# A change to a kernel

A Trainium2 kernel in Tile for eight cores. Each change is traced through the code before it is run; then its result is given, and at the end why.

## The inputs

From the reference program:

~~~python
kernel_name = 'mk_conv_seq_d2_conv_nchw512_r2_df1198'
~~~

The reference program's inputs, by name, type and shape, before any split over the cores:

~~~text
x: bfloat16 [4, 256, 32, 32]
L0_conv_wq: bfloat16 [256, 256]
L0_conv_wk: bfloat16 [256, 256]
L0_conv_wv: bfloat16 [256, 256]
L0_conv_dw_kernel: bfloat16 [768, 1, 5, 5]
L0_conv_pw_kernel: bfloat16 [768, 8, 1, 1]
L0_conv_proj_kernel: bfloat16 [256, 512, 1, 1]
L0_conv_bn_gamma: bfloat16 [256]
L0_conv_bn_beta: bfloat16 [256]
L0_conv_bn_mean: bfloat16 [256]
L0_conv_bn_var: bfloat16 [256]
L1_conv_f_w: bfloat16 [256, 256]
L1_conv_f_b: bfloat16 [256]
L1_conv_g_w: bfloat16 [256, 256]
L1_conv_g_b: bfloat16 [256]
L1_conv_h_w: bfloat16 [256, 256]
L1_conv_h_b: bfloat16 [256]
L1_conv_o_w: bfloat16 [256, 256]
L1_conv_o_b: bfloat16 [256]
~~~

## The kernel

This version passes the check below.

~~~python
import ml_dtypes
import numpy as np
from concourse import bass, mybir
from concourse.kernels.custom_comms.operand import DstId, remote_transfer
from concourse.libnrt import PhysicalAddress, get_dma_mask_from_physical, logical_to_physical_core_id
BF = mybir.dt.bfloat16
F32 = mybir.dt.float32
AF = mybir.ActivationFunctionType
ALU = mybir.AluOpType
AX = mybir.AxisListType
POOL = mybir.EngineType.Pool
G8 = [list(range(8))]
BN_EPS = 1e-5
NORM_EPS = 1e-5
ATT_EPS = 1e-15
NT = 8
NG = 4
def input_shard_spec():
    return {
        "x": (("core_a", "core_b"), None, None, None),
        "L0_conv_wk": ("hbm", None),
        "L0_conv_dw_kernel": ("hbm", None, None, None),
        "L0_conv_pw_kernel": ("hbm", None, None, None),
    }
def phys(arm, rank):
    lg = arm.logical - arm.logical % 8 + rank
    return logical_to_physical_core_id(lg, arm.node_id_4, trn_type="TRN2")
def route(arm, rank):
    ph = phys(arm, rank)
    return PhysicalAddress.from_phys(ph), get_dma_mask_from_physical(phys(arm, arm.logical % 8), ph)
def mask_to_zero(arm, rank):
    return get_dma_mask_from_physical(phys(arm, rank), phys(arm, 0))
def halves(mask):
    es = [1 << e for e in range(16) if mask >> e & 1]
    return [sum(es[:len(es) // 2]), sum(es[len(es) // 2:])]
def first_engines(mask, n):
    es = [e for e in range(16) if mask >> e & 1][:n]
    return sum(1 << e for e in es)
def const_table():
    p = np.arange(128)
    ident = np.eye(128)
    mask8 = (p[:, None] // 8 == p[None, :] // 8)
    fold = (p[:, None] % 32 == np.arange(32)[None, :])
    mask32 = ((p[:, None] % 32) // 8 == np.arange(32)[None, :] // 8)
    e = np.arange(33)
    maskb = (p[:, None, None] // 32 == np.arange(4)[None, :, None]) & ((e[None, None, :] == 32) | ((p[:, None, None] % 32) // 8 == e[None, None, :] // 8))
    rep = (p[:, None] % 32 == p[None, :] % 32)
    c32 = np.arange(32)
    maskx = (p[:, None, None, None] // 32 == np.arange(4)[None, None, :, None]) & (
        c32[None, None, None, :] == 4 * np.arange(4)[None, :, None, None] + (p[:, None, None, None] % 32) // 8)
    expand = p[:, None] % 32 == p[None, :] // 8
    return np.concatenate([ident, mask8, fold, mask32, maskb.reshape(128, 132), rep, maskx.reshape(128, 512), expand], axis=1).astype(ml_dtypes.bfloat16)
def kernel(tc, ins, outs):
    nc = tc.nc
    pid = nc.partition_id()
    half = pid & 1
    with (
        tc.sbuf_pool(name="sb", bufs=1) as sb,
        tc.sbuf_pool(name="wk", bufs=2) as wkp,
        tc.psum_pool(name="ps", bufs=1) as ps,
        tc.manual_schedule(),
    ):
        body(tc, nc, pid, half, ins, outs[0], sb, wkp, ps)
def body(tc, nc, pid, half, ins, out, sb, wkp, ps):
    def T(shape, name, dt=BF):
        return sb.tile(shape, dt, name=name)
    def bank(i, shape=(128, 512), dt=F32):
        return ps.tile(list(shape), dt, name=f"bank{i}", offset=i * 2048)
    def banks2(i):
        return ps.tile([128, 2, 512], F32, name=f"banks{i}", offset=i * 2048)
    turn = {"d": 0, "b": 0}
    def D2():
        turn["d"] ^= 1
        return banks2(2 - 2 * turn["d"])
    def B1(shape=(128, 512), dt=F32):
        turn["b"] += 1
        return bank(4 + (turn["b"] - 1) % 4, shape, dt)
    mm = nc.tensor.matmul
    act = nc.scalar.activation
    V = nc.vector
    w5 = T([128, 5, 256], "w5")
    xs = T([128, 2, 1024], "xs")
    cst = T([128, 1220], "cst")
    dw = T([128, 3, 25], "dw")
    pw = T([128, 3, 8], "pw")
    tab = nc.inline_tensor(const_table(), name="ctab")
    xv = ins["x"][0].rearrange("(t p) h w -> p t (h w)", p=128)
    dwv = ins["L0_conv_dw_kernel"].rearrange("(h t d) o a b -> t h d (o a b)", t=3, d=8)
    pwv = ins["L0_conv_pw_kernel"].rearrange("(h t d) i a b -> t h d (i a b)", t=3, d=8)
    nc.sync.dma_start(out=w5[:, 0:2, :], in_=ins["L0_conv_wq"].rearrange("(s p) c -> p s c", p=128))
    nc.scalar.dma_start(out=cst[:, 0:288], in_=tab[:, 0:288])
    nc.gpsimd.dma_start(out=pw[:, 1, :], in_=pwv[1])
    nc.gpsimd.dma_start(out=dw[:, 1, :], in_=dwv[1])
    nc.sync.dma_start(out=w5[:, 2, :], in_=ins["L0_conv_wk"][:, :])
    nc.scalar.dma_start(out=w5[:, 3:5, :], in_=ins["L0_conv_wv"].rearrange("(s p) c -> p s c", p=128))
    nc.sync.dma_start(out=xs[:, :, 0:512], in_=xv[:, :, 0:512])
    nc.scalar.dma_start(out=xs[:, :, 512:1024], in_=xv[:, :, 512:1024])
    for t in (2, 0):
        nc.sync.dma_start(out=pw[:, t, :], in_=pwv[t])
        nc.sync.dma_start(out=dw[:, t, :], in_=dwv[t])
    nc.scalar.preload_act_table_set("natural_log_exp_and_others")
    nc.sync.dma_start(out=cst[:, 288:1220], in_=tab[:, 288:1220])
    wn = {}
    for k in ("f", "g", "h", "o"):
        wn[k] = T([128, 2, 256], "w_" + k)
        nc.sync.dma_start(out=wn[k][:], in_=ins[f"L1_conv_{k}_w"].rearrange("(t p) c -> p t c", p=128))
    projn = T([128, 2, 512], "projn")
    nc.sync.dma_start(out=projn[:], in_=ins["L0_conv_proj_kernel"].rearrange("(t p) k a b -> p t (k a b)", p=128))
    vec = {}
    for k in ("L0_conv_bn_var", "L0_conv_bn_gamma", "L0_conv_bn_mean", "L0_conv_bn_beta", "L1_conv_f_b", "L1_conv_h_b", "L1_conv_o_b"):
        vec[k] = T([128, 2], "v_" + k)
        nc.sync.dma_start(out=vec[k][:], in_=ins[k].rearrange("(t p) -> p t", p=128))
    ident = cst[:, 0:128]
    mask8 = cst[:, 128:256]
    fold = cst[:, 256:288]
    mask32 = cst[:, 288:320]
    maskb = cst[:, 320:452].rearrange("p (c m) -> p c m", m=33)
    rep = cst[:, 452:580]
    maskx = cst[:, 580:1092].rearrange("p (r m) -> p r m", r=4)
    expand = cst[:, 1092:1220]
    eps_bn = T([128, 1], "eps_bn", F32)
    eps_at = T([128, 1], "eps_at", F32)
    warm = T([128, 512], "warm")
    V.memset(warm[:], 0.0)
    V.memset(eps_bn[:], BN_EPS)
    V.memset(eps_at[:], ATT_EPS)
    pads = [T([128, 36, 2, 18], f"pad{t}") for t in range(3)]
    W = [T([128, 6, 6, 2, 2, 32], f"W{t}") for t in range(3)]
    VT = T([128, NT, 129], "VT")
    VTc = T([128, 8, 4, 33], "VTc")
    PO = nc.gpsimd
    def clear(t, e):
        e.memset(W[t][:, 5, :, 0, :, :], 0.0)
        e.memset(W[t][:, 0, :, 1, :, :], 0.0)
        e.memset(W[t][:, :, 5, :, 0, :], 0.0)
        e.memset(W[t][:, :, 0, :, 1, :], 0.0)
        e.memset(pads[t][:, 0:2, :, :], 0.0)
        e.memset(pads[t][:, 34:36, :, :], 0.0)
        e.memset(pads[t][:, :, :, 0:1], 0.0)
        e.memset(pads[t][:, :, :, 17:18], 0.0)
    clear(1, V)
    clear(2, PO)
    wps = B1()
    for _ in range(8):
        mm(wps[:], warm[:, 0:128], warm[:], start=True, stop=True)
    pwf = T([128, 3, 16, 8], "pwf")
    pwT = T([128, 3, 32], "pwT")
    def pointwise(ts):
        pwp = B1()
        for t in ts:
            V.tensor_tensor(
                pwf[:, t, :, :],
                pw[:, t, :].unsqueeze(1).to_broadcast([128, 16, 8]),
                mask8.rearrange("p (g c) -> p g c", c=8),
                ALU.mult,
            )
            mm(pwp[:, t * 32:(t + 1) * 32], pwf[:, t, :, :].rearrange("p g c -> p (g c)"), fold, start=True, stop=True)
        step = ts[1] - ts[0] if len(ts) > 1 else 1
        V.tensor_copy(pwT[:, ts[0]:ts[-1] + 1:step, :], pwp[:, 0:96].rearrange("p (t m) -> p t m", m=32)[:, ts[0]:ts[-1] + 1:step, :])
    def phase(t, py, px):
        return W[t][:, py:py + 5, px:px + 5, py, px, :]
    def taps(t, engs):
        V.tensor_tensor(
            phase(t, 0, 0),
            dw[:, t, :].rearrange("p (a b) -> p a b", b=5).unsqueeze(3).to_broadcast([128, 5, 5, 32]),
            pwT[:, t, :].unsqueeze(1).unsqueeze(1).to_broadcast([128, 5, 5, 32]),
            ALU.mult,
        )
        for i, e in enumerate(engs):
            dst = phase(t, (i + 1) // 2, (i + 1) % 2)
            if e == "a":
                act(dst, phase(t, 0, 0), AF.Copy)
            elif e == "v":
                V.tensor_copy(dst, phase(t, 0, 0))
            else:
                PO.tensor_copy(dst, phase(t, 0, 0))
    qr = T([128, 1024], "qr")
    def qkv(t, engs):
        for h in range(2):
            ps = B1()
            for ct in range(2):
                mm(ps[:], WT[:, ct, t, :], xs[:, ct, h * 512:(h + 1) * 512], start=ct == 0, stop=ct == 1)
            dst = pads[t][:, 2 + 16 * h:18 + 16 * h, :, 1:17]
            src = ps[:].rearrange("p (a x b) -> p a b x", x=16, b=2)
            if engs[h] == "a":
                act(dst, src, AF.Copy)
            else:
                V.tensor_copy(dst, src)
    def conv(t, acc, lo, hi):
        for k in range(lo, hi):
            iy, ix = divmod(k, 6)
            for r in range(4):
                mm(
                    acc[r // 2][:, r % 2, 0:256],
                    W[t][32 * r:32 * r + 32, iy, ix, :, :, :].rearrange("p a b m -> p (a b m)"),
                    pads[t][32 * r:32 * r + 32, iy:iy + 31:2, ix % 2, ix // 2:ix // 2 + 16],
                    start=k == 0,
                    stop=k == 35,
                )
    pointwise([1])
    taps(1, "vvp")
    clear(0, PO)
    PO.memset(VT[:, :, 128:129], 1.0)
    PO.memset(VTc[:, :, :, 32:33], 1.0)
    WT = T([128, 2, 3, 128], "WT")
    for ct in range(2):
        tp = B1((128, 1024), BF)
        for s in range(5):
            nc.tensor.transpose(tp[:, s * 128:(s + 1) * 128], w5[:, s, ct * 128:(ct + 1) * 128], ident)
        act(
            WT[:, ct, :, :].rearrange("p t (h d) -> p t h d", d=8),
            tp[:, bass.ds(half * 256, 384)].rearrange("p (h t d) -> p t h d", t=3, d=8),
            AF.Copy,
        )
    for _ in range(3):
        mm(wps[:], warm[:, 0:128], warm[:], start=True, stop=True)
    qkv(1, "av")
    qkv(2, "aa")
    qkv(0, "aa")
    kacc = [D2(), D2()]
    conv(1, kacc, 0, 18)
    pointwise([0, 2])
    taps(2, "pva")
    kk = T([128, 32, 2, 16], "kk")
    vv = T([128, 32, 2, 16], "vv")
    V.tensor_scalar(kk[:], pads[1][:, 2:34, :, 1:17], 0.0, None, ALU.max)
    V.tensor_copy(vv[:], pads[2][:, 2:34, :, 1:17])
    conv(1, kacc, 18, 36)
    for b in range(2):
        V.tensor_scalar(qr[:].rearrange("p (a x b) -> p a b x", x=16, b=2)[:, :, b, :], pads[0][:, 2:34, b, 1:17], 0.0, None, ALU.max)
    kc = T([128, 4, 256], "kc")
    act(kc[:, 0:2, :], kacc[0][:, :, 0:256], AF.Relu)
    V.tensor_scalar(kc[:, 2:4, :], kacc[1][:, :, 0:256], 0.0, None, ALU.max)
    KT = T([128, NT, 128], "KT")
    for dst, src in ((KT[:], kk), (VT[:, :, 0:128], vv)):
        tp = B1((128, 1024), BF)
        for nt in range(NT):
            nc.tensor.transpose(tp[:, nt * 128:(nt + 1) * 128], src[:, nt * 4:nt * 4 + 4, :, :].rearrange("p a b x -> p (a b x)"), ident)
        if src is kk:
            V.tensor_copy(dst, tp[:].rearrange("p (n m) -> p n m", m=128))
        else:
            act(dst, tp[:].rearrange("p (n m) -> p n m", m=128), AF.Copy)
    taps(0, "pva")
    vacc = [D2(), D2()]
    conv(2, vacc, 0, 12)
    sps = B1()
    for nt in range(NT):
        mm(sps[:, 0:129], KT[:, nt, :], VT[:, nt, :], start=nt == 0, stop=nt == NT - 1)
    Sm = T([128, 128], "Sm")
    Sk = T([128, 128], "Sk")
    ksum = T([128, 1], "ksum", F32)
    V.tensor_copy(ksum[:], sps[:, 128:129])
    V.tensor_tensor(Sm[:], sps[:, 0:128], mask8, ALU.mult)
    V.tensor_scalar(Sk[:], mask8, ksum[:], None, ALU.mult)
    conv(2, vacc, 12, 36)
    vc = T([128, 4, 256], "vc")
    act(vc[:, 0:2, :], vacc[0][:, :, 0:256], AF.Copy)
    V.tensor_copy(vc[:, 2:4, :], vacc[1][:, :, 0:256])
    raw_mine = T([128, 1024], "raw_mine")
    lnd = T([128, 1024], "lnd", F32)
    rden = T([128, 1024], "rden")
    nps = []
    for h in range(2):
        sl = slice(h * 512, (h + 1) * 512)
        dps = B1()
        mm(dps[:], Sk[:], qr[:, sl], start=True, stop=True)
        act(lnd[:, sl], dps[:], AF.Ln, bias=eps_at[:])
        act(rden[:, sl], lnd[:, sl], AF.Exp, scale=-1.0)
        nps.append(B1())
        mm(nps[h][:], Sm[:], qr[:, sl], start=True, stop=True)
        V.tensor_tensor(raw_mine[:, sl], nps[h][:], rden[:, sl], ALU.mult)
    def tokens(src, evac):
        tp = B1((128, 1024), BF)
        for r in range(4):
            for j in range(2):
                i = 2 * r + j
                nc.tensor.transpose(tp[:, i * 128:(i + 1) * 128], src[:, r, j * 128:(j + 1) * 128], ident)
        evac(tp)
    KTc = T([128, 8, 128], "KTc")
    tokens(kc, lambda tp: V.tensor_copy(KTc[:].rearrange("p i m -> p (i m)"), tp[:]))
    qacc = [D2(), D2()]
    conv(0, qacc, 0, 12)
    tokens(vc, lambda tp: V.tensor_copy(VTc[:, :, :, 0:32], tp[:].rearrange("p (i c m) -> p i c m", i=8, c=4)))
    lnv = T([128, 2], "lnv", F32)
    inv = T([128, 2], "inv", F32)
    shift = T([128, 2], "shift", F32)
    act(lnv[:], vec["L0_conv_bn_var"][:], AF.Ln, bias=eps_bn[:])
    act(inv[:], lnv[:], AF.Exp, scale=-0.5)
    V.tensor_tensor(inv[:], inv[:], vec["L0_conv_bn_gamma"][:], ALU.mult)
    V.tensor_tensor(shift[:], inv[:], vec["L0_conv_bn_mean"][:], ALU.mult)
    V.tensor_tensor(shift[:], vec["L0_conv_bn_beta"][:], shift[:], ALU.subtract)
    projs = T([128, 2, 512], "projs")
    projT = T([128, 4, 256], "projT")
    for cot in range(2):
        V.tensor_scalar(projs[:, cot, :], projn[:, cot, :], inv[:, cot:cot + 1], None, ALU.mult)
    conv(0, qacc, 12, 20)
    scp = [B1(), B1()]
    for r in range(4):
        for j in range(2):
            mm(scp[r // 2][:, (r % 2) * 132:(r % 2) * 132 + 132], KTc[:, 2 * r + j, :],
               VTc[:, 2 * r + j, :, :].rearrange("p c m -> p (c m)"), start=j == 0, stop=j == 1)
    scm = T([128, 4, 4, 33], "scm")
    for k in range(2):
        V.tensor_tensor(scm[:, 2 * k:2 * k + 2, :, :], scp[k][:, 0:264].rearrange("p (r c m) -> p r c m", r=2, c=4),
                        maskb.unsqueeze(1).to_broadcast([128, 2, 4, 33]), ALU.mult)
    conv(0, qacc, 20, 28)
    ppt = B1((128, 1024), BF)
    for cot in range(2):
        for kt in range(4):
            nc.tensor.transpose(ppt[:, kt * 256 + cot * 128:kt * 256 + cot * 128 + 128], projs[:, cot, kt * 128:(kt + 1) * 128], ident)
    ppv = ppt[:].rearrange("p (s m) -> p s m", s=2)
    act(projT[:, 0:4:2, :], ppv[:, :, bass.ds(half * 256, 256)], AF.Copy)
    act(projT[:, 1:4:2, :], ppv[:, :, bass.ds(half * -256 + 256, 256)], AF.Copy)
    scf = B1()
    for c in range(4):
        mm(scf[:, 0:132], rep, scm[:, :, c, :], start=c == 0, stop=c == 3)
    Smc = T([128, 4, 32], "Smc")
    Skx = T([128, 4, 128], "Skx")
    scv = scf[:, 0:132].rearrange("p (r m) -> p r m", r=4)
    V.tensor_copy(Smc[:], scv[:, :, 0:32])
    V.tensor_tensor(Skx[:], scv[:, :, 32:33].to_broadcast([128, 4, 128]), maskx, ALU.mult)
    conv(0, qacc, 28, 32)
    conv(0, qacc, 32, 36)
    qc = T([128, 4, 256], "qc")
    act(qc[:, 0:2, :], qacc[0][:, :, 0:256], AF.Relu)
    V.tensor_scalar(qc[:, 2:4, :], qacc[1][:, :, 0:256], 0.0, None, ALU.max)
    rawpeer = T([128, 1024], "rawpeer")
    convpeer = [T([128, 512], f"convpeer{h}") for h in range(2)]
    outb = [T([128, 2, 4, 256], f"outb{g}") for g in range(4)]
    conv_mine = [T([128, 512], f"conv_mine{h}") for h in range(2)]
    with tc.collective(
        replica_groups=G8,
        shared_outs=[rawpeer[:]] + [c[:] for c in convpeer] + [o[:] for o in outb],
        sems=8,
    ) as cc:
        def pair_send(sem, src, dst):
            for arm in tc.SwitchCoreId([POOL], n=512):
                r = arm.logical % 8
                pa, m = route(arm, r ^ 1)
                cc.remote_dma_fused([remote_transfer(dst_ids=[DstId(pa.rid, pa.pnc)], dma_engine_mask=m, remote_sem=sem.sem, src=src, dst=dst)])
        pair_send(cc.sems[0], raw_mine[:], rawpeer[:])
        cc.wait_inc(cc.sems[0], 16, acquire=[rawpeer[:]])
        y = T([128, 2, 1024], "y")
        st = T([128, 2, 2, 6], "st", F32)
        mv = T([128, 2, 2], "mv", F32)
        rstd = T([128, 2], "rstd", F32)
        yp = [[None, None], [None, None]]
        def plain(h, cot):
            cs = slice(cot * 128, (cot + 1) * 128)
            ts = slice(h * 512, (h + 1) * 512)
            p = yp[h][cot] = bank(((4, 6), (7, 5))[h][cot])
            mm(p[:], ident, xs[:, cot, ts], start=True, stop=False)
            mm(p[:], projT[:, 0, cs], raw_mine[:, ts], start=False, stop=False)
            mm(p[:], projT[:, 1, cs], rawpeer[:, ts], start=False, stop=False)
        def conv_part(h, cot, src, k):
            mm(yp[h][cot][:], projT[:, 2 + k, cot * 128:(cot + 1) * 128], src[:], start=False, stop=k == 1)
        plain(0, 0)
        dn = bank(5)
        for r in range(4):
            mm(dn[:, 0:256], Skx[:, r, :], qc[:, r, :], start=r == 0, stop=r == 3)
        nd = [D2(), D2()]
        for c in range(4):
            for r in range(4):
                mm(nd[c // 2][32 * r:32 * r + 32, c % 2, 0:256], Smc[32 * c:32 * c + 32, r, :], qc[32 * c:32 * c + 32, r, :], start=True, stop=True)
        lnc = T([128, 256], "lnc", F32)
        rdc = T([128, 256], "rdc")
        num = T([128, 2, 2, 256], "num", F32)
        act(lnc[:], dn[:, 0:256], AF.Ln, bias=eps_at[:])
        act(rdc[:], lnc[:], AF.Exp, scale=-1.0)
        V.tensor_copy(num[:, 0, :, :], nd[0][:, :, 0:256])
        act(num[:, 1, :, :], nd[1][:, :, 0:256], AF.Copy)
        plain(0, 1)
        for c in range(4):
            mm(nd[c // 2][:, c % 2, 256:512], expand[32 * c:32 * c + 32, :], rdc[32 * c:32 * c + 32, :], start=True, stop=True)
        owT = T([128, 2, 256], "owT")
        otp = bank(5, (128, 1024), BF)
        for cot in range(2):
            for kt in range(2):
                nc.tensor.transpose(otp[:, kt * 256 + cot * 128:kt * 256 + cot * 128 + 128], wn["o"][:, cot, kt * 128:(kt + 1) * 128], ident)
        act(owT[:].rearrange("p t m -> p (t m)"), otp[:, 0:512], AF.Copy)
        plain(1, 0)
        plain(1, 1)
        for h in range(2):
            for k in range(2):
                V.tensor_tensor(conv_mine[h][:].rearrange("p (y a x b) -> p a b y x", a=2, x=16, b=2)[:, k, :, :, :],
                                num[:, k, :, h * 128:(h + 1) * 128].rearrange("p b (y x) -> p b y x", x=16),
                                nd[k][:, :, 256 + h * 128:384 + h * 128].rearrange("p b (y x) -> p b y x", x=16), ALU.mult)
        for arm in tc.SwitchCoreId([POOL], n=512):
            pa, m = route(arm, arm.logical % 8 ^ 1)
            for h in range(2):
                cc.remote_dma_fused([remote_transfer(dst_ids=[DstId(pa.rid, pa.pnc)], dma_engine_mask=m, remote_sem=cc.sems[1 + h].sem,
                                                     src=conv_mine[h][:], dst=convpeer[h][:])])
        for h in range(2):
            cc.wait_inc(cc.sems[1 + h], 16, acquire=[convpeer[h][:]])
        conv_part(0, 0, conv_mine[0], 0)
        ohT = T([128, 2, 256], "ohT")
        ohp = bank(0)
        for ct in range(2):
            for kt in range(2):
                mm(ohp[:, ct * 256:(ct + 1) * 256], wn["h"][:, kt, ct * 128:(ct + 1) * 128], owT[:, kt, :], start=kt == 0, stop=kt == 1)
        act(ohT[:].rearrange("p t m -> p (t m)"), ohp[:], AF.Copy)
        tiny = bank(1)
        for t in range(2):
            for kt in range(2):
                mm(tiny[:, t:t + 1], wn["g"][:, kt, t * 128:(t + 1) * 128], vec["L1_conv_f_b"][:, kt:kt + 1], start=kt == 0, stop=kt == 1)
        for t in range(2):
            for kt in range(2):
                mm(tiny[:, 2 + t:3 + t], owT[:, kt, t * 128:(t + 1) * 128], vec["L1_conv_h_b"][:, kt:kt + 1], start=kt == 0, stop=kt == 1)
        Aw = T([128, 2, 256], "Aw")
        aps = bank(2)
        for ct in range(2):
            for ot in range(2):
                mm(aps[:, ct * 256:(ct + 1) * 256], wn["f"][:, ot, ct * 128:(ct + 1) * 128], wn["g"][:, ot, :], start=ot == 0, stop=ot == 1)
        act(Aw[:].rearrange("p t m -> p (t m)"), aps[:], AF.Copy)
        gfb = T([128, 2], "gfb", F32)
        obias = T([128, 2], "obias", F32)
        V.tensor_copy(gfb[:], tiny[:, 0:2])
        V.tensor_tensor(obias[:], tiny[:, 2:4], vec["L1_conv_o_b"][:], ALU.add)
        rstd_ln = T([128, 2], "rstd_ln", F32)
        mu = T([128, 2], "mu")
        As = T([128, 2, 256], "As")
        def close(h, cot):
            conv_part(h, cot, convpeer[h], 1)
            V.bn_stats(st[:, cot, h, :], yp[h][cot][:])
        def evac(h, cot):
            act(y[:, cot, h * 512:(h + 1) * 512], yp[h][cot][:], AF.Identity, bias=shift[:, cot:cot + 1])
        def aggregate(cot):
            V.bn_aggr(mv[:, cot, :], st[:, cot, :, :].rearrange("p a b -> p (a b)"))
            act(rstd_ln[:, cot:cot + 1], mv[:, cot, 1:2], AF.Ln, bias=eps_bn[:])
        def power(cot):
            act(rstd[:, cot:cot + 1], rstd_ln[:, cot:cot + 1], AF.Exp, scale=-0.5)
        def mean(cot):
            V.tensor_tensor(mu[:, cot:cot + 1], mv[:, cot, 0:1], shift[:, cot:cot + 1], ALU.add)
        def scale(cot):
            V.tensor_scalar(As[:, cot, :], Aw[:, cot, :], rstd[:, cot:cot + 1], None, ALU.mult)
        close(0, 0)
        evac(0, 0)
        conv_part(1, 0, conv_mine[1], 0)
        close(1, 0)
        evac(1, 0)
        conv_part(0, 1, conv_mine[0], 0)
        close(0, 1)
        aggregate(0)
        evac(0, 1)
        power(0)
        conv_part(1, 1, conv_mine[1], 0)
        close(1, 1)
        mean(0)
        aggregate(1)
        power(1)
        mean(1)
        scale(0)
        scale(1)
        evac(1, 1)
        spare = bank(0)
        for _ in range(2):
            mm(spare[:], warm[:, 0:128], warm[:], start=True, stop=True)
        def own(t):
            return y[:, t, :].rearrange("p (g j m) -> p g (j m)", g=4, j=2)[:, :, bass.ds(half * 128, 128)]
        ZT = T([128, NT, 256], "ZT")
        def values(n2, b, e):
            zp = bank(b)
            for i in range(2):
                nt = 2 * n2 + i
                for ct in range(2):
                    mm(zp[:, i * 256:(i + 1) * 256], y[:, ct, nt * 128:(nt + 1) * 128], ohT[:, ct, :], start=ct == 0, stop=ct == 1)
            dst = ZT[:, 2 * n2:2 * n2 + 2, :].rearrange("p i m -> p (i m)")
            if e == "v":
                V.tensor_copy(dst, zp[:])
            else:
                act(dst, zp[:], AF.Copy)
        values(0, 2, "v")
        values(1, 3, "a")
        bps = bank(1)
        U = T([128, 2, 512], "U")
        bb = T([128, 2], "bb", F32)
        bbr = T([128, 2], "bbr", F32)
        ups = [bank(6), bank(7)]
        for ct in range(2):
            for t in range(2):
                mm(ups[t][:], As[:, ct, t * 128:(t + 1) * 128], own(ct), start=ct == 0, stop=ct == 1)
            if ct == 0:
                for u in range(2):
                    for kt in range(2):
                        mm(bps[:, u:u + 1], As[:, kt, u * 128:(u + 1) * 128], mu[:, kt:kt + 1], start=kt == 0, stop=kt == 1)
        V.tensor_tensor(bb[:], gfb[:], bps[:, 0:2], ALU.subtract)
        V.tensor_tensor(bbr[:], bb[:], rstd[:], ALU.mult)
        for ks in (slice(0, 128), slice(128, 512)):
            act(U[:, 0, ks], ups[0][:, ks], AF.Identity, bias=bbr[:, 0:1], scale=rstd[:, 0:1])
            V.tensor_scalar(U[:, 1, ks], ups[1][:, ks], bb[:, 1:2], rstd[:, 1:2], ALU.add, ALU.mult)
        yob = T([128, 2, 512], "yob")
        for t in range(2):
            PO.tensor_scalar(yob[:, t, :].rearrange("p (g m) -> p g m", g=4), own(t), obias[:, t:t + 1], None, ALU.add)
        Ps = [T([128, 1024], f"P{g}") for g in range(4)]
        PTs = [T([128, 1024], f"PT{g}") for g in range(4)]
        mx = T([128, 4, 2], "mx", F32)
        nmx = T([128, 4], "nmx", F32)
        ss = T([128, 4, 2], "ss", F32)
        rs = T([128, 4], "rs", F32)
        def energy(g, b):
            ep = [bank(b), bank(b + 1)]
            for h in range(2):
                for ct in range(2):
                    mm(ep[h][:], U[:, ct, g * 128:(g + 1) * 128], y[:, ct, h * 512:(h + 1) * 512], start=ct == 0, stop=ct == 1)
                V.tensor_reduce(mx[:, g, h:h + 1], ep[h][:], AX.X, ALU.max)
            V.tensor_reduce(nmx[:, g:g + 1], mx[:, g, :], AX.X, ALU.max, negate=True)
            for h in range(2):
                act(Ps[g][:, h * 512:(h + 1) * 512], ep[h][:], AF.Exp, bias=nmx[:, g:g + 1], accum_out=ss[:, g, h:h + 1])
        def normalise(g):
            V.tensor_tensor(rs[:, g:g + 1], ss[:, g, 0:1], ss[:, g, 1:2], ALU.add)
            V.reciprocal(rs[:, g:g + 1], rs[:, g:g + 1])
            V.tensor_scalar(Ps[g][:], Ps[g][:], rs[:, g:g + 1], None, ALU.mult)
        def transpose(g, b, e):
            ptp = bank(b, (128, 1024), BF)
            for nt in range(NT):
                nc.tensor.transpose(ptp[:, nt * 128:(nt + 1) * 128], Ps[g][:, nt * 128:(nt + 1) * 128], ident)
            if e == "v":
                V.tensor_copy(PTs[g][:], ptp[:])
            else:
                act(PTs[g][:], ptp[:], AF.Copy)
        def result(g, ts, b):
            fp = bank(b)
            for t in ts:
                for nt in range(NT):
                    mm(fp[:, t * 128:(t + 1) * 128], ZT[:, nt, t * 128:(t + 1) * 128], PTs[g][:, nt * 128:(nt + 1) * 128], start=nt == 0, stop=nt == NT - 1)
            a, z = ts[0], ts[-1] + 1
            V.tensor_tensor(outb[g][:, a:z, 0, 0:128], fp[:, a * 128:z * 128].rearrange("p (t m) -> p t m", m=128), yob[:, a:z, g * 128:(g + 1) * 128], ALU.add)
        energy(0, 0)
        energy(1, 4)
        values(2, 2, "a")
        values(3, 3, "a")
        normalise(0)
        energy(2, 6)
        transpose(0, 2, "a")
        normalise(1)
        energy(3, 0)
        result(0, (0, 1), 4)
        transpose(1, 3, "v")
        normalise(2)
        result(1, (0, 1), 5)
        transpose(2, 2, "v")
        normalise(3)
        result(2, (0,), 4)
        transpose(3, 3, "v")
        result(2, (1,), 6)
        result(3, (0,), 5)
        result(3, (1,), 7)
        pieces = [(0, (0, 1)), (1, (0, 1)), (2, (0, 1)), (3, (0,)), (3, (1,))]
        for arm in tc.SwitchCoreId([POOL], n=512):
            r = arm.logical % 8
            pa, m = route(arm, 0)
            for i, (g, ts) in enumerate(pieces):
                if r:
                    ms = [m] if len(ts) == 1 else halves(m)
                    cc.remote_dma_fused([
                        remote_transfer(dst_ids=[DstId(pa.rid, pa.pnc)], dma_engine_mask=k, remote_sem=cc.sems[3 + i].sem, src=outb[g][:, t, 0, 0:128],
                                        dst=outb[g][:, t, r // 2, r % 2 * 128:r % 2 * 128 + 128])
                        for t, k in zip(ts, ms)
                    ])
                else:
                    cc.wait_inc(cc.sems[3 + i], sum(bin(mask_to_zero(arm, k)).count("1") for k in range(1, 8)), acquire=[outb[g][:, ts[0]:ts[-1] + 1, :, :]])
    ov = out.rearrange("b (t p) h w -> p t b (h w)", p=128)
    with tc.If(pid == 0):
        for g in range(NG):
            for t in range(2):
                nc.sync.dma_start(out=ov[:, t, :, g * 256:(g + 1) * 256], in_=outb[g][:, t, :, :])
~~~

## The check

Each version is built for the chip and then run in the instruction-level simulator with its race detector on. The run must end, and the outputs must be finite and agree with the reference within bounds. A version can fail by a data race, a semaphore race, a deadlock, NaN or inf, wrong values, a read of memory that it has not written, or a refusal by the build. The simulator fills memory that was never written with NaN and refuses most reads of bytes that still belong to an earlier tile. Tile gives a tile its slot at its first write; tiles of one tag take their slots in the order in which the code first writes them, while other ready work may be reordered; a deadlock over slots is found when the kernel is built.

## Change 1, to the kernel above

~~~diff
--- before.py
+++ after.py
@@ -331,7 +331,7 @@
     with tc.collective(
         replica_groups=G8,
         shared_outs=[rawpeer[:]] + [c[:] for c in convpeer] + [o[:] for o in outb],
-        sems=8,
+        sems=9,
     ) as cc:
         def pair_send(sem, src, dst):
             for arm in tc.SwitchCoreId([POOL], n=512):
@@ -399,23 +399,20 @@
             for kt in range(2):
                 mm(ohp[:, ct * 256:(ct + 1) * 256], wn["h"][:, kt, ct * 128:(ct + 1) * 128], owT[:, kt, :], start=kt == 0, stop=kt == 1)
         act(ohT[:].rearrange("p t m -> p (t m)"), ohp[:], AF.Copy)
-        tiny = bank(1)
-        for t in range(2):
-            for kt in range(2):
-                mm(tiny[:, t:t + 1], wn["g"][:, kt, t * 128:(t + 1) * 128], vec["L1_conv_f_b"][:, kt:kt + 1], start=kt == 0, stop=kt == 1)
-        for t in range(2):
-            for kt in range(2):
-                mm(tiny[:, 2 + t:3 + t], owT[:, kt, t * 128:(t + 1) * 128], vec["L1_conv_h_b"][:, kt:kt + 1], start=kt == 0, stop=kt == 1)
-        Aw = T([128, 2, 256], "Aw")
-        aps = bank(2)
-        for ct in range(2):
-            for ot in range(2):
-                mm(aps[:, ct * 256:(ct + 1) * 256], wn["f"][:, ot, ct * 128:(ct + 1) * 128], wn["g"][:, ot, :], start=ot == 0, stop=ot == 1)
-        act(Aw[:].rearrange("p t m -> p (t m)"), aps[:], AF.Copy)
         gfb = T([128, 2], "gfb", F32)
         obias = T([128, 2], "obias", F32)
-        V.tensor_copy(gfb[:], tiny[:, 0:2])
-        V.tensor_tensor(obias[:], tiny[:, 2:4], vec["L1_conv_o_b"][:], ALU.add)
+        aps = [bank(1), bank(2)]
+        tiny = bank(3)
+        def product(ct):
+            for ot in range(2):
+                mm(aps[ct][:, 0:256], wn["f"][:, ot, ct * 128:(ct + 1) * 128], wn["g"][:, ot, :], start=ot == 0, stop=ot == 1)
+        def offsets():
+            for t in range(2):
+                for kt in range(2):
+                    mm(tiny[:, t:t + 1], wn["g"][:, kt, t * 128:(t + 1) * 128], vec["L1_conv_f_b"][:, kt:kt + 1], start=kt == 0, stop=kt == 1)
+            for t in range(2):
+                for kt in range(2):
+                    mm(tiny[:, 2 + t:3 + t], owT[:, kt, t * 128:(t + 1) * 128], vec["L1_conv_h_b"][:, kt:kt + 1], start=kt == 0, stop=kt == 1)
         rstd_ln = T([128, 2], "rstd_ln", F32)
         mu = T([128, 2], "mu")
         As = T([128, 2, 256], "As")
@@ -432,7 +429,7 @@
         def mean(cot):
             V.tensor_tensor(mu[:, cot:cot + 1], mv[:, cot, 0:1], shift[:, cot:cot + 1], ALU.add)
         def scale(cot):
-            V.tensor_scalar(As[:, cot, :], Aw[:, cot, :], rstd[:, cot:cot + 1], None, ALU.mult)
+            V.tensor_scalar(As[:, cot, :], aps[cot][:, 0:256], rstd[:, cot:cot + 1], None, ALU.mult)
         close(0, 0)
         evac(0, 0)
         conv_part(1, 0, conv_mine[1], 0)
@@ -443,15 +440,19 @@
         aggregate(0)
         evac(0, 1)
         power(0)
+        product(0)
         conv_part(1, 1, conv_mine[1], 0)
         close(1, 1)
+        product(1)
+        offsets()
         mean(0)
         aggregate(1)
         power(1)
+        scale(0)
         mean(1)
-        scale(0)
         scale(1)
         evac(1, 1)
+        V.tensor_copy(gfb[:], tiny[:, 0:2])
         spare = bank(0)
         for _ in range(2):
             mm(spare[:], warm[:, 0:128], warm[:], start=True, stop=True)
@@ -469,9 +470,9 @@
                 V.tensor_copy(dst, zp[:])
             else:
                 act(dst, zp[:], AF.Copy)
-        values(0, 2, "v")
-        values(1, 3, "a")
-        bps = bank(1)
+        values(0, 4, "v")
+        values(1, 5, "a")
+        bps = bank(3)
         U = T([128, 2, 512], "U")
         bb = T([128, 2], "bb", F32)
         bbr = T([128, 2], "bbr", F32)
@@ -489,63 +490,97 @@
             act(U[:, 0, ks], ups[0][:, ks], AF.Identity, bias=bbr[:, 0:1], scale=rstd[:, 0:1])
             V.tensor_scalar(U[:, 1, ks], ups[1][:, ks], bb[:, 1:2], rstd[:, 1:2], ALU.add, ALU.mult)
         yob = T([128, 2, 512], "yob")
+        V.tensor_tensor(obias[:], tiny[:, 2:4], vec["L1_conv_o_b"][:], ALU.add)
         for t in range(2):
             PO.tensor_scalar(yob[:, t, :].rearrange("p (g m) -> p g m", g=4), own(t), obias[:, t:t + 1], None, ALU.add)
         Ps = [T([128, 1024], f"P{g}") for g in range(4)]
         PTs = [T([128, 1024], f"PT{g}") for g in range(4)]
-        mx = T([128, 4, 2], "mx", F32)
+        mx = T([128, 2], "mx", F32)
         nmx = T([128, 4], "nmx", F32)
         ss = T([128, 4, 2], "ss", F32)
         rs = T([128, 4], "rs", F32)
-        def energy(g, b):
-            ep = [bank(b), bank(b + 1)]
+        def energy(g, ep):
             for h in range(2):
                 for ct in range(2):
-                    mm(ep[h][:], U[:, ct, g * 128:(g + 1) * 128], y[:, ct, h * 512:(h + 1) * 512], start=ct == 0, stop=ct == 1)
-                V.tensor_reduce(mx[:, g, h:h + 1], ep[h][:], AX.X, ALU.max)
-            V.tensor_reduce(nmx[:, g:g + 1], mx[:, g, :], AX.X, ALU.max, negate=True)
-            for h in range(2):
-                act(Ps[g][:, h * 512:(h + 1) * 512], ep[h][:], AF.Exp, bias=nmx[:, g:g + 1], accum_out=ss[:, g, h:h + 1])
-        def normalise(g):
-            V.tensor_tensor(rs[:, g:g + 1], ss[:, g, 0:1], ss[:, g, 1:2], ALU.add)
-            V.reciprocal(rs[:, g:g + 1], rs[:, g:g + 1])
-            V.tensor_scalar(Ps[g][:], Ps[g][:], rs[:, g:g + 1], None, ALU.mult)
-        def transpose(g, b, e):
+                    mm(ep[h], U[:, ct, g * 128:(g + 1) * 128], y[:, ct, h * 512:(h + 1) * 512], start=ct == 0, stop=ct == 1)
+        def peak(g, ep):
+            V.tensor_reduce(nmx[:, g:g + 1], ep[:], AX.XY, ALU.max, negate=True)
+        def exponent(g, ep):
+            act(Ps[g][:], ep[:].rearrange("p a b -> p (a b)"), AF.Exp, bias=nmx[:, g:g + 1], accum_out=ss[:, g, 0:1])
+        def scaled(g, lo, hi):
+            V.tensor_scalar(Ps[g][:, lo:hi], Ps[g][:, lo:hi], rs[:, g:g + 1], None, ALU.mult)
+        def transpose(g, b, lo=0, hi=NT):
             ptp = bank(b, (128, 1024), BF)
-            for nt in range(NT):
+            for nt in range(lo, hi):
                 nc.tensor.transpose(ptp[:, nt * 128:(nt + 1) * 128], Ps[g][:, nt * 128:(nt + 1) * 128], ident)
+            return ptp
+        def keep(g, ptp, e, lo=0, hi=1024):
             if e == "v":
-                V.tensor_copy(PTs[g][:], ptp[:])
+                V.tensor_copy(PTs[g][:, lo:hi], ptp[:, lo:hi])
             else:
-                act(PTs[g][:], ptp[:], AF.Copy)
-        def result(g, ts, b):
-            fp = bank(b)
-            for t in ts:
-                for nt in range(NT):
-                    mm(fp[:, t * 128:(t + 1) * 128], ZT[:, nt, t * 128:(t + 1) * 128], PTs[g][:, nt * 128:(nt + 1) * 128], start=nt == 0, stop=nt == NT - 1)
+                act(PTs[g][:, lo:hi], ptp[:, lo:hi], AF.Copy)
+        def mix(g, t, fp, lo=0, hi=NT):
+            for nt in range(lo, hi):
+                mm(fp[:, t * 128:(t + 1) * 128], ZT[:, nt, t * 128:(t + 1) * 128], PTs[g][:, nt * 128:(nt + 1) * 128], start=nt == 0, stop=nt == NT - 1)
+        def finish(g, ts, fp):
             a, z = ts[0], ts[-1] + 1
             V.tensor_tensor(outb[g][:, a:z, 0, 0:128], fp[:, a * 128:z * 128].rearrange("p (t m) -> p t m", m=128), yob[:, a:z, g * 128:(g + 1) * 128], ALU.add)
-        energy(0, 0)
-        energy(1, 4)
-        values(2, 2, "a")
-        values(3, 3, "a")
-        normalise(0)
-        energy(2, 6)
-        transpose(0, 2, "a")
-        normalise(1)
-        energy(3, 0)
-        result(0, (0, 1), 4)
-        transpose(1, 3, "v")
-        normalise(2)
-        result(1, (0, 1), 5)
-        transpose(2, 2, "v")
-        normalise(3)
-        result(2, (0,), 4)
-        transpose(3, 3, "v")
-        result(2, (1,), 6)
-        result(3, (0,), 5)
-        result(3, (1,), 7)
-        pieces = [(0, (0, 1)), (1, (0, 1)), (2, (0, 1)), (3, (0,)), (3, (1,))]
+        values(3, 4, "a")
+        eps = {g: banks2(b) for g, b in ((0, 0), (1, 2), (3, 6))}
+        for g in (0, 1, 3):
+            energy(g, [eps[g][:, 0, :], eps[g][:, 1, :]])
+        peak(0, eps[0])
+        exponent(0, eps[0])
+        peak(1, eps[1])
+        values(2, 5, "a")
+        V.reciprocal(rs[:, 0:1], ss[:, 0, 0:1])
+        scaled(0, 0, 1024)
+        exponent(1, eps[1])
+        e2 = [bank(0), bank(1)]
+        energy(2, [e2[0][:], e2[1][:]])
+        t0 = transpose(0, 4)
+        keep(0, t0, "a")
+        for h in range(2):
+            V.tensor_reduce(mx[:, h:h + 1], e2[h][:], AX.X, ALU.max)
+        V.reciprocal(rs[:, 1:2], ss[:, 1, 0:1])
+        V.tensor_reduce(nmx[:, 2:3], mx[:], AX.X, ALU.max, negate=True)
+        scaled(1, 0, 1024)
+        for h in range(2):
+            act(Ps[2][:, h * 512:(h + 1) * 512], e2[h][:], AF.Exp, bias=nmx[:, 2:3], accum_out=ss[:, 2, h:h + 1])
+        peak(3, eps[3])
+        exponent(3, eps[3])
+        t1 = transpose(1, 5)
+        keep(1, t1, "v")
+        f0 = bank(2)
+        mix(0, 0, f0)
+        mix(0, 1, f0)
+        V.tensor_tensor(rs[:, 2:3], ss[:, 2, 0:1], ss[:, 2, 1:2], ALU.add)
+        V.reciprocal(rs[:, 2:3], rs[:, 2:3])
+        finish(0, (0, 1), f0)
+        scaled(2, 0, 512)
+        V.reciprocal(rs[:, 3:4], ss[:, 3, 0:1])
+        scaled(2, 512, 1024)
+        scaled(3, 0, 1024)
+        f1 = bank(3)
+        mix(1, 0, f1)
+        mix(1, 1, f1)
+        t2a = transpose(2, 4, 0, 4)
+        keep(2, t2a, "a", 0, 512)
+        t2b = transpose(2, 0, 4, 8)
+        finish(1, (0, 1), f1)
+        keep(2, t2b, "v", 512, 1024)
+        t3 = transpose(3, 5)
+        keep(3, t3, "v")
+        f2 = [bank(2), bank(1)]
+        for t in range(2):
+            mix(2, t, f2[t], 0, 4)
+            mix(2, t, f2[t], 4, 8)
+            finish(2, (t,), f2[t])
+        f3 = [bank(6), bank(7)]
+        for t in range(2):
+            mix(3, t, f3[t])
+            finish(3, (t,), f3[t])
+        pieces = [(0, (0, 1)), (1, (0, 1)), (2, (0,)), (2, (1,)), (3, (0,)), (3, (1,))]
         for arm in tc.SwitchCoreId([POOL], n=512):
             r = arm.logical % 8
             pa, m = route(arm, 0)
~~~

### Trace

1. The diff, in order.
 - `sems=8` becomes `sems=9`.
 - `tiny` moves from bank 1 to bank 3. `aps` becomes two tiles, banks 1 and 2. `Aw` disappears. `product(ct)` and `offsets()` are defined and called later. The reads into `gfb` and `obias` move.
 - `scale` reads `aps[cot][:, 0:256]` in PSUM.
 - `product(0)`, `product(1)`, `offsets()` enter the close sequence, and `scale(0)` goes before `mean(1)`. The `gfb` copy follows `evac(1, 1)`.
 - `values(0)` and `values(1)` use banks 4 and 5. `bps` uses bank 3.
 - The `obias` add stands after the `U` writes, before `yob`.
 - `mx` shrinks to [128, 2]. Energy, peak, exponent, transpose, mix and finish replace the softmax tail, over banks 0 to 7.
 - `pieces` grows from 5 to 6.

2. Semaphores. The sends use `cc.sems[3 + i]` with i from 0 to 5, so the highest index is 8, inside 9. Does the wait count still match for the split group 2? For (2, (0,)) and (2, (1,)), `ms = [m]`, so each sender k uses its whole mask to core 0. The receiver sums the bits of `mask_to_zero(arm, k)` for k = 1..7. Each piece has its own semaphore. The acquires are `outb[2][:, 0:1]` and `outb[2][:, 1:2]`, disjoint. This closes.

3. The products. `product(0)` writes `aps[0][:, 0:256]` in bank 1 with start at ot=0 and stop at ot=1. `product(1)` does the same in bank 2. The old owners of banks 0 to 3 are the `nd` tiles, whose last reads are the four `conv_mine` multiplies, earlier in the code. `scale(0)` comes after `power(0)` and `power(1)`, and takes one PSUM tensor and a [128, 1] SBUF scalar, which VectorE may do. The fp32 source replaces a bf16 one, so rounding only improves. Closed.

4. `offsets()` writes columns 0 to 3 of `tiny`, one group after another. Each start clears the bank's bits, but a finished group accumulates no more and its data stay, as the Trainium skill's PSUM page says of cleared bits. `owT`, `wn` and `vec` were written earlier. Closed for values.

5. Bank 3 over time. After `nd[1]`, the tiles on it are `tiny = bank(3)`, then `bps = bank(3)`, then `eps[1] = banks2(2)`, then `f1 = bank(3)`. `bank` makes a new tile with `offset=i * 2048` on every call, so `tiny` and `bps` are two tiles on the same 2 KiB. In code order:
 - PE: `offsets()` writes `tiny`.
 - V: `V.tensor_copy(gfb[:], tiny[:, 0:2])`.
 - PE: `mm(bps[:, u:u + 1], As[...], mu[...])`, the first write of `bps`.
 - V: `V.tensor_tensor(bb[:], gfb[:], bps[:, 0:2], ALU.subtract)`, then `bbr`.
 - V: the `U[:, 1, ks]` writes, twice, with `bb` as a scalar.
 - V: `V.tensor_tensor(obias[:], tiny[:, 2:4], ...)`.
 Does `tiny` have a reader after the first write of the tile that takes its bank? It does: `obias`.

6. What that does. A tile gets its place at its first write, and the earlier holder gives it up through a release that depends on all of its accessors. The accessors of `tiny` include the `obias` add. So the first `bps` matmul must wait for `obias`. The kernel runs under `tc.manual_schedule()`, so V keeps the written order: `obias` stands behind `bb`. `bb` reads `bps[:, 0:2]` and needs the `bps` matmuls. The ring is: `bps` matmul waits for the release of `tiny`, that waits for `obias`, that stands behind `bb` on V, and `bb` waits for the `bps` matmul.

7. Could disjoint columns break the ring? `bps` uses columns 0 and 1, `obias` reads 2 and 3. By bytes the data of columns 2 and 3 would survive. But the slot is a whole bank (PSUM tiles are padded to one bank), and the release is per tile, not per column. Could reordering free it? The code is under the manual schedule, and even moving `obias` before `bb` would have to leave the written V order. In the earlier version `gfb` and `obias` both stood before `bps = bank(1)` was written, so the ring is new. The finding stands.

8. The other bank successions, one pass:
 - Bank 4: `yp[0][0]` read by `evac(0, 0)`, then `values(0, 4)`, `values(3, 4)`, `t0`, `t2a`. Each evacuation precedes the next first write.
 - Bank 5: `yp[1][1]` read by `evac(1, 1)`, `values(1, 5)`, `values(2, 5)`, `t1`, `t3`, likewise.
 - Banks 0 and 1: `spare` has no reader and `aps[0]` was read by `scale(0)`; `eps[0]`, read by `exponent(0)`, comes before `e2`. Then `t2b` on 0 and `f2[1]` on 1 follow the `Ps[2]` exponents.
 - Banks 2 and 3: `eps[1]` ends at `exponent(1)`, before `f0` and `f1`; `f2[0]` on 2 follows `finish(0, ...)`.
 - Banks 6 and 7: `ups` read by the `U` writes, `eps[3]` ends at `exponent(3)`, then `f3`.
 No other tile has a reader behind its successor's first write.

9. Softmax sums. For g = 0, 1, 3 one activation covers 1024 columns and `ss[:, g, 0:1]` holds the whole sum. For g = 2 both halves are written and added. `mx` is read only after both halves are written. `peak` reduces [128, 2, 512] over both free axes; the skill's advanced page allows several PSUM banks in one read. `mix(2, t, ..., 0, 4)` and `4, 8` keep start at nt=0 and stop at nt=7. `ZT` blocks 0 to 7 are all written before the first mix. Closed.

10. Weighing. The semaphores, values and the rest of the banks close. The one fault is bank 3, met before any of the softmax code: a tile is still to be read behind an instruction that depends on the successor of its slot. That is certain under the written order, and a cycle over slots is found at the build. A lesser possibility is that the late read is refused as bytes of another tile. Forecast: a deadlock over the slot of `tiny` and `bps`.

Verdict before the run: it deadlocks (chance of passing: 10 in 100).

### Result

The version deadlocked.

~~~text
concourse.bass_interp.DeadlockException: Deadlock detected!
Tile bank3_2531 (needed by I-2539, InstMatmult from kernel.py::486) is waiting for a slot of tag 'offset=6144 bytes=2048 bufs=1 align_bytes=32' of pool 'ps' (bufs=1); all of that tag's slots are held by bank3_2473.
If the tiles on a line above must be live at the same time, raise bufs= for their tag or give some of them another tag.
If tiles on the same bytes must be live at the same time, give one of them other bytes, for example with offset= or a larger ring window.
Core 0, ins I-2540, InstMatmult from kernel.py::486 deadlocked waiting for instruction I-2539, InstMatmult from kernel.py::486 to start in instruction I-2540
Core 0, ins I-2541, InstMatmult from kernel.py::486 deadlocked waiting for instruction I-2540, InstMatmult from kernel.py::486 to start in instruction I-2541
Core 0, ins I-2543, InstMatmult from kernel.py::482 deadlocked waiting for instruction I-2542, InstMatmult from kernel.py::486 to start in instruction I-2543
Core 0, ins I-2544, InstMatmult from kernel.py::482 deadlocked waiting for instruction I-2543, InstMatmult from kernel.py::482 to start in instruction I-2544
Core 0, ins I-2545, InstTensorTensor from kernel.py::487 deadlocked waiting for instruction I-2540, InstMatmult from kernel.py::486 to complete in instruction I-2545
Core 0, ins I-2545, InstTensorTensor from kernel.py::487 deadlocked waiting for instruction I-2542, InstMatmult from kernel.py::486 to complete in instruction I-2545
Core 0, ins I-2546, InstTensorTensor from kernel.py::488 deadlocked waiting for instruction I-2545, InstTensorTensor from kernel.py::487 to complete in instruction I-2546
Core 0, ins I-2547, InstActivation from kernel.py::490 deadlocked waiting for instruction I-2543, I
~~~

## Trying a fix

Steps 5 to 7 found it: bank3_2531 is bps, holder bank3_2473 is tiny, and I-2545 at line 487 is the bb subtraction behind which the obias add stands. The message is cut. A repair must put tiny's last read before bps's first write; beside the gfb copy suffices.

~~~diff
--- before.py
+++ after.py
@@ -454,4 +454,5 @@
         evac(1, 1)
         V.tensor_copy(gfb[:], tiny[:, 0:2])
+        V.tensor_tensor(obias[:], tiny[:, 2:4], vec["L1_conv_o_b"][:], ALU.add)
         spare = bank(0)
         for _ in range(2):
@@ -491,5 +492,4 @@
             V.tensor_scalar(U[:, 1, ks], ups[1][:, ks], bb[:, 1:2], rstd[:, 1:2], ALU.add, ALU.mult)
         yob = T([128, 2, 512], "yob")
-        V.tensor_tensor(obias[:], tiny[:, 2:4], vec["L1_conv_o_b"][:], ALU.add)
         for t in range(2):
             PO.tensor_scalar(yob[:, t, :].rearrange("p (g m) -> p g m", g=4), own(t), obias[:, t:t + 1], None, ALU.add)
~~~

Both reads of tiny then depend only on offsets() and loaded vectors, so its release no longer waits for bb and bps can take bank 3. No tile, count or value changes. The remaining risk is a fault in the softmax tail that the deadlock hid: a bank succession, the two-bank reduction or the sixth piece. The bank order recounted there shows no late reader, so a pass is likely. Chance of passing: 88 in 100.

The patched version passed the check.

The pass confirms that the late `obias` add held the ring and that no second fault shows in the check; the patched version was not run on a chip. The patch cures the fault. It gives up the change's late place for `obias`, behind the `U` writes. By the code, `bps = bank(2)` would be another place to mend: `aps[1]` is last read by `scale(1)`, which `bps` needs anyway. So the sentence before the patch, that a repair must put the last read of `tiny` before the first write of `bps`, is too strict: it holds only while the two share a bank and the read would otherwise stand behind `bb`.

## Why change 1 failed

A tile that takes a PSUM slot waits at its first write for every accessor of the earlier tile, whichever columns they touch, so under a manual schedule no accessor may stand behind an instruction on its engine that needs the new tile. The message gives the wait for the slot, and the code gives the order on the vector queue.

In the original kernel `tiny` and `bps` shared bank 1 the same way, but `obias` stood right after the `gfb` copy, ahead of the first `bps` write.

On a chip. The build stops while the instructions are being ordered, so no program exists and nothing reaches a chip.

The trace in hindsight. The forecast was right. Steps 5 to 7 decided it. Step 6 leaned on the manual schedule keeping the written order; the printed part of the message has no line for `obias`, but the deadlock and the pass of the patched version, which moves only the `obias` add, bear it out.

Step 3 is false where it says "The old owners of banks 0 to 3 are the `nd` tiles": that holds for banks 1, 2 and 3, but bank 0 had passed to `ohp = bank(0)`, read by the activation into `ohT`. The `aps` tiles use banks 1 and 2, so nothing turned on it.

Step 10's lesser possibility, a refused read of another tile's bytes, did not occur; the pass of the patched version supports steps 2, 4, 8 and 9 in the simulator.

To carry over. When a read of a PSUM tile is moved later under a manual schedule, check whether another tile on the same bank is first written before it, and whether an instruction ahead of the moved read on its engine needs that later tile, directly or through other instructions; disjoint columns do not free the slot.
